# A change to a kernel

A Trainium2 kernel in raw Bass. Each change is traced through the code before it is run; then its result is given, and at the end why.

## The inputs

From the reference program:

~~~python
kernel_name = 'mk_prb_d1_jaxref_r8_7cb9b8'
~~~

The reference program's inputs, by name, type and shape:

~~~text
L0_attn_x: float32 [32, 256, 128]
L0_attn_nm_w1: float32 [128, 128]
L0_attn_nm_b1: float32 [128]
L0_attn_nm_w2: float32 [128, 128]
L0_attn_nm_b2: float32 [128]
L0_attn_q_w: float32 [128, 128]
L0_attn_q_b: float32 [128]
L0_attn_k_w: float32 [128, 128]
L0_attn_k_b: float32 [128]
L0_attn_v_w: float32 [128, 128]
L0_attn_v_b: float32 [128]
L0_ffn_gate_w: float32 [16, 128]
L0_ffn_expert_bias: float32 [16]
L0_ffn_w_gate: float32 [16, 128, 128]
L0_ffn_w_up: float32 [16, 128, 128]
L0_ffn_w_down: float32 [16, 128, 128]
L0_ffn_shared_gate_w: float32 [128, 128]
L0_ffn_shared_up_w: float32 [128, 128]
L0_ffn_shared_down_w: float32 [128, 128]
~~~

## The kernel

This version passes the check below. Parts that the changes do not touch are left out, as marked.

~~~python
from contextlib import ExitStack
import concourse.bass as bass
from concourse import mybir
F32 = mybir.dt.float32
F32R = mybir.dt.float32r
BF16 = mybir.dt.bfloat16
ALU = mybir.AluOpType
ACT = mybir.ActivationFunctionType
AX = mybir.AxisListType
P = 128
SEQ = 256
SEQS = 32
T = 512
TILES = T // P
NB = T // SEQ
GROUPS = SEQS * SEQ // T
E = 16
TOPK = 8
STEPS = E + 1
HALF = 32
WIN = P + HALF
EPS = 1e-5
ROUTE_SCALE = 2.826
SCALE = float(P) ** -0.5
MASKED = -1e30
TAKEN = -3e38
CHUNK = 4
NCHUNK = E // CHUNK
# ... lines 29 to 34 stand in the diff
NH = 4
EARLY = 8
def hbuf(par, s):
    p = par * STEPS + s
    return NH - 1 if p == 2 * STEPS - 1 else p % (NH - 1)
def hdist(par, s):
# ... lines 41 to 47 stand in the diff
            return ctx.enter_context(nc.sbuf_tensor(name, shape, dt))
        def pb(name):
            return ctx.enter_context(nc.psum_tensor(name, [P, T], F32))
# ... lines 51 to 66 stand in the diff
        stats = sb("stats", [P, TILES, 6])
        mv = sb("mv", [P, TILES, 2])
        var_eps = sb("var_eps", [P, TILES])
        rstd = sb("rstd", [P, TILES])
        xn = sb("xn", [P, TILES, P])
        xn_t = [[sb(f"xn_hi{i}", [P, T], F32R), sb(f"xn_lo{i}", [P, T], F32R)] for i in range(2)]
# ... lines 73 to 87 stand in the diff
        score = sb("score", [P, TILES, E])
        select = sb("select", [P, TILES, E])
        top8 = sb("top8", [P, TILES, TOPK])
        rest = sb("rest", [P, TILES, E])
        weight = sb("weight", [P, TILES, E])
        wsum = sb("wsum", [P, TILES])
        winv = sb("winv", [P, TILES])
        comb = sb("comb", [P, TILES, 2 * E])
        comb_t = sb("comb_t", [E, T])
        comb_b = sb("comb_b", [P, E, T])
        silu = [sb(f"silu{i}", [P, T]) for i in range(2)]
        silu_c = [sb(f"silu_c{i}", [P, T]) for i in range(2)]
        h_t = [[sb(f"h_hi{i}", [P, T], F32R), sb(f"h_lo{i}", [P, T], F32R)] for i in range(NH)]
        ps_g = [pb(f"ps_g{i}") for i in range(2)]
        ps_u = [pb(f"ps_u{i}") for i in range(2)]
        ps_y = pb("ps_y")
        bank = [pb(f"bank{i}") for i in range(3)]
        score_bank = [bank[2], bank[1]]
        s_watt_in = sem("watt_loaded")
        s_ebias_in = sem("ebias_loaded")
        s_expw_in = [sem(f"expw_loaded{i}") for i in range(len(EXPW))]
        s_xin = [sem(f"x_loaded{i}") for i in range(2)]
        s_xres = [sem(f"xres_loaded{i}") for i in range(2)]
# ... lines 111 to 123 stand in the diff
        s_g = sem("gate_prod_ready")
        s_u = sem("up_prod_ready")
        s_silu = sem("silu_ready")
        s_silu_c = sem("silu_c_ready")
        s_h = sem("h_ready")
        s_h_hi = sem("h_hi_ready")
        s_h_lo = sem("h_lo_ready")
        s_down = sem("down_done")
        s_y_out = sem("y_evacuated")
# ... lines 133 to 141 stand in the diff
        block = ctx.enter_context(nc.Block())
        def program(prologue, slot, finish):
            prologue()
            for g in range(GROUPS):
                for s in range(STEPS):
                    slot(g, g % 2, s)
            finish()
        def first(g):
            return g == 0
        def last(g, ahead=0):
            return g >= GROUPS - 1 - ahead
        def after(g, par, s):
            return (g, par, s + 1) if s + 1 < STEPS else (g + 1, 1 - par, 0)
        def before(g, par, s, k=1):
            return (g, par, s - k) if s >= k else (g - 1, 1 - par, STEPS + s - k)
        def flat(t):
            return t[:].rearrange("p a d -> p (a d)")
        def halves(b):
            return b[:].rearrange("p (t c) -> p t c", t=2)[:, :, 0:WIN]
        @block.sync
        def _(sp):
            def load_x(g, par):
                sp.dma_start(xin[par][:], x[g * T:(g + 1) * T, :].rearrange("(a p) d -> p a d", p=P))\
                    .then_inc(s_xin[par], 16)
            def load_res(g, par):
                sp.dma_start(xres[par][:], x_t[:, g * T:(g + 1) * T]).then_inc(s_xres[par], 16)
            def store_y(g, par):
                sp.wait_ge(s_y_out, g + 1)
                sp.dma_start(out_t[:, g * T:(g + 1) * T], xres[par][:]).then_inc(s_stored[par], 16)
            def store_comb(g, par):
                sp.wait_ge(S["comb_t"], g + 1)
                sp.dma_start(c_dram[par * E:(par + 1) * E, :], comb_t[:]).then_inc(s_comb_st[par], 16)
                sp.wait_ge(s_comb_st[par], 8 * (g + (2 - par)))
            def spread(g, par, c, fresh):
                if not fresh:
                    sp.wait_ge(s_silu_c, E * (g - 1) + CHUNK * (c + 1))
                sp.dma_start(comb_b[:, c * CHUNK:(c + 1) * CHUNK, :],
                             c_dram[par * E + c * CHUNK:par * E + (c + 1) * CHUNK, :]
                             .rearrange("(o e) t -> o e t", o=1)
                             .to_broadcast([P, CHUNK, T])).then_inc(s_comb_b[c], 16)
            def prologue():
                load_x(0, 0)
                sp.dma_start(att_raw[:], watt).then_inc(s_watt_in, 16)
                sp.dma_start(ebias[:], expert_bias.to_broadcast([P, E])).then_inc(s_ebias_in, 16)
# ... lines 186 to 191 stand in the diff
                for c in range(NCHUNK):
                    spread(0, 0, c, True)
            def slot(g, par, s):
                if s == 3:
                    if not first(g):
                        store_y(g - 1, 1 - par)
                    if not last(g):
                        if not first(g):
                            sp.wait_ge(s_stored[1 - par], 8 * (g - 1 + (1 + par)))
                        load_res(g + 1, 1 - par)
                    if not last(g, 1):
                        sp.wait_ge(S["xn"], g + 1)
# ... lines 204 to 208 left out
            def finish():
                store_y(GROUPS - 1, (GROUPS - 1) % 2)
                sp.wait_ge(s_stored[0], 16 * GROUPS // 2)
                sp.wait_ge(s_stored[1], 16 * GROUPS // 2)
            program(prologue, slot, finish)
        @block.tensor
        def _(pe):
            mm = nc.tensor.matmul
            def project(dst, w, parts):
                for n, (a, b) in enumerate(PAIRS3):
                    done = mm(dst[:], att_w[a][:, w, :], parts[b][:], start=n == 0, stop=n == 2)
                return done
            def turn(dst, src):
                for a in range(TILES):
                    done = nc.tensor.transpose(dst[:, a * P:(a + 1) * P], src[:, a * P:(a + 1) * P], ident[:])
                return done
            def gate(par):
                for a in range(TILES):
                    for n in range(2):
                        done = mm(bank[0][:, a * 2 * E:(a + 1) * 2 * E], xn_t[par][n][:, a * P:(a + 1) * P],
                                  gate_w[:], start=n == 0, stop=n == 1)
                done.then_inc(S["gate_mm"], 1)
            def comb_turn(dst):
                for a in range(TILES):
                    done = nc.tensor.transpose(dst[0:2 * E, a * P:(a + 1) * P], comb[:, a, :], ident[:])
                done.then_inc(S["comb_tp"], 1)
            def scores(seq):
                dst = score_bank[seq]
# ... lines 237 to 246 stand in the diff
                for kb in range(2):
                    for t in range(2):
                        c = kb * (SEQ - (P - HALF)) + t * P
                        done = nc.tensor.transpose(dst[:, c:c + P],
                                                   prob_n[:, 2 * seq + t, kb * P:(kb + 1) * P], ident[:])
                done.then_inc(S[f"pt{seq}"], 1)
# ... lines 253 to 262 stand in the diff
                if first(g):
                    if s < EARLY:
                        pe.wait_ge(s_expw, s + 1)
                    else:
                        pe.wait_ge(s_expw_late, s + 1 - EARLY)
                if not first(g) or s >= 2:
                    pe.wait_ge(s_silu, step - 1)
                for n, (a, b) in enumerate(PAIRS3):
                    done = mm(ps_g[i][:], exp_w[a][:, s, 0:P], xn_t[par][b][:], start=n == 0, stop=n == 2)
                done.then_inc(s_g, 1)
            def up_proj(g, par, s):
                step = g * STEPS + s
                i = (par + s) % 2
                if not first(g) or s >= 2:
                    pe.wait_ge(s_h_lo, step - 1)
                for n, (a, b) in enumerate(PAIRS3):
                    done = mm(ps_u[i][:], exp_w[a][:, s, P:2 * P], xn_t[par][b][:], start=n == 0, stop=n == 2)
                done.then_inc(s_u, 1)
            def down(g, par, s):
                step = g * STEPS + s
                if s == 0 and not first(g):
                    pe.wait_ge(s_y_out, g)
                pe.wait_ge(s_h_lo, step + 1)
                i = hbuf(par, s)
                for n, (a, b) in enumerate(PAIRS3):
                    done = mm(ps_y[:], exp_w[a][:, s, 2 * P:3 * P], h_t[i][b][:],
                              start=s == 0 and n == 0, stop=s == STEPS - 1 and n == 2,
# ... lines 290 to 346 stand in the diff
                    comb_turn(bank[1])
                if s == 13 and more:
                    hid_proj(g + 1, 1 - par)
# ... lines 350 to 372 stand in the diff
                if not (last(g) and s == STEPS - 1):
                    gate_proj(*after(g, par, s))
                att_early(g, par, s)
                if not first(g) or s >= LAG:
                    down(*before(g, par, s, LAG))
                att_late(g, par, s)
                up_proj(g, par, s)
                if s == 7:
# ... lines 381 to 386 stand in the diff
        @block.scalar
        def _(act):
            A = nc.scalar.activation
            def expw_hi(s):
                for i, (lo, hi) in enumerate(EXPW):
                    if s == lo:
                        act.wait_ge(s_expw_in[i], 16)
                A(exp_w[0][:, s, :], exp_raw[:, s, :], ACT.Copy).then_inc(s_expw_hi, 1)
            def xn_hi(g, par):
                act.wait_ge(S["xn_tp"], g + 1)
                A(xn_t[par][0][:], bank[1][:], ACT.Copy).then_inc(S["xn_hi"], 1)
            def gate_exp(g):
                act.wait_ge(S["gate_s"], g + 1)
                A(flat(gate_e), flat(gate_s), ACT.Exp, scale=-1.0).then_inc(S["gate_e"], 1)
            def comb_out(g, par):
# ... lines 402 to 431 stand in the diff
                A(silu[i][:], ps_g[i][:], ACT.Silu).then_inc(s_silu, 1)
            def h_hi(g, par, s):
                step = g * STEPS + s
                d = hdist(par, s)
                act.wait_ge(s_h, step + 1)
                if not first(g) or s >= d:
                    act.wait_ge(s_down, step - d + 1)
                A(h_t[hbuf(par, s)][0][:], ps_u[(par + s) % 2][:], ACT.Copy).then_inc(s_h_hi, 1)
            def prologue():
                act.wait_ge(s_watt_in, 16)
# ... lines 442 to 459 stand in the diff
            def att(g, par, s):
                more = not last(g)
# ... lines 462 to 468 stand in the diff
                    if more:
                        gate_exp(g + 1)
# ... lines 471 to 490 stand in the diff
                else:
                    h_hi(*before(g, par, s))
                if s == 6:
                    prob_exp(g, 1)
                if not (last(g) and s == STEPS - 1):
                    gate_silu(*after(g, par, s))
                att(g, par, s)
            def finish():
                h_hi(GROUPS - 1, (GROUPS - 1) % 2, STEPS - 1)
            program(prologue, slot, finish)
        @block.vector
        def _(dve):
            V = nc.vector
            def expw_lo(s):
                dve.wait_ge(s_expw_hi, s + 1)
                V.tensor_tensor(exp_w[1][:, s, :], exp_raw[:, s, :], exp_w[0][:, s, :].bitcast(F32),
                                ALU.subtract).then_inc(s_expw_late, 1)
            def moments(g, par):
                dve.wait_ge(s_xin[par], 8 * (g + (2 - par)))
                for a in range(TILES):
                    done = V.bn_stats(stats[:, a, :], xin[par][:, a, :])
                done.then_inc(S["bn"], 1)
            def variance(g):
                dve.wait_ge(S["bn"], g + 1)
                for a in range(TILES):
                    done = V.bn_aggr(mv[:, a, :], stats[:, a, :])
                done.then_inc(S["aggr"], 1)
                dve.wait_ge(S["aggr"], g + 1)
                V.tensor_scalar(var_eps[:], mv[:, :, 1], EPS, None, ALU.add).then_inc(S["var_eps"], 1)
            def normalise(g, par):
                dve.wait_ge(S["rstd"], g + 1)
                for a in range(TILES):
                    done = V.tensor_scalar(xn[:, a, :], xin[par][:, a, :], mv[:, a, 0:1],
                                           rstd[:, a:a + 1], ALU.subtract, ALU.mult)
                done.then_inc(S["xn"], 1)
            def xn_lo(g, par):
                dve.wait_ge(S["xn_hi"], g + 1)
                V.tensor_tensor(xn_t[par][1][:], bank[1][:], xn_t[par][0][:].bitcast(F32), ALU.subtract)\
                    .then_inc(S["xn_lo"], 1)
            def gate_sum(g):
                dve.wait_ge(S["gate_mm"], g + 1)
                both = bank[0][:, 0:TILES * 2 * E].rearrange("p (a n e) -> p a n e", a=TILES, n=2)
                V.tensor_reduce(gate_s[:], both.rearrange("p a n e -> p a e n"), AX.X, ALU.add)\
                    .then_inc(S["gate_s"], 1)
            def route_scores(g):
                dve.wait_ge(S["gate_e"], g + 1)
                V.tensor_scalar(gate_1[:], gate_e[:], 1.0, None, ALU.add).then_inc(S["gate_1"], 1)
                dve.wait_ge(S["gate_1"], g + 1)
                V.reciprocal(score[:], gate_1[:]).then_inc(S["score"], 1)
                dve.wait_ge(S["score"], g + 1)
                V.tensor_tensor(select[:], score[:], ebias[:].rearrange("p (o e) -> p o e", o=1)
                                .to_broadcast([P, TILES, E]), ALU.add).then_inc(S["select"], 1)
            def route_max(g):
                dve.wait_ge(S["select"], g + 1)
                for a in range(TILES):
                    done = V.max(top8[:, a, :], select[:, a, :])
                done.then_inc(S["top8"], 1)
            def route_match(g):
                dve.wait_ge(S["top8"], g + 1)
                for a in range(TILES):
                    done = V.match_replace(out=rest[:, a, :], in_to_replace=top8[:, a, :],
                                           in_values=select[:, a, :], imm_value=TAKEN)
                done.then_inc(S["rest"], 1)
            def route_sum(g):
                dve.wait_ge(S["rest"], g + 1)
                V.scalar_tensor_tensor(out=weight[:], in0=rest[:], scalar=TAKEN, in1=score[:],
                                       op0=ALU.is_equal, op1=ALU.mult).then_inc(S["weight"], 1)
                dve.wait_ge(S["weight"], g + 1)
                V.tensor_reduce(wsum[:], weight[:], AX.X, ALU.add).then_inc(S["wsum"], 1)
            def route_weights(g):
                dve.wait_ge(S["wsum"], g + 1)
                V.reciprocal(winv[:], wsum[:]).then_inc(S["winv"], 1)
                dve.wait_ge(S["winv"], g + 1)
                V.scalar_tensor_tensor(out=comb[:, :, 0:E], in0=weight[:], scalar=ROUTE_SCALE,
                                       in1=winv[:].rearrange("p (a o) -> p a o", o=1)
                                       .to_broadcast([P, TILES, E]),
                                       op0=ALU.mult, op1=ALU.mult).then_inc(S["comb"], 1)
            def hid_lo(g):
                dve.wait_ge(S["hid"], g + 1)
# ... lines 570 to 601 stand in the diff
                route_match(0)
# ... lines 603 to 620 stand in the diff
                V.reciprocal(row_inv[:, n], row_sum[:, n]).then_inc(S[f"inv{seq}"], 1)
                dve.wait_ge(S[f"inv{seq}"], g + 1)
                for t in range(2):
                    c = t * (P - HALF)
                    done = V.tensor_scalar(prob_n[:, 2 * seq + t, c:c + WIN], prob[:, 2 * seq + t, :],
                                           row_inv[:, 2 * seq + t:2 * seq + t + 1], None, ALU.mult)
# ... lines 627 to 634 stand in the diff
                if first(g) and 0 < s <= STEPS - EARLY:
                    expw_lo(s + EARLY - 1)
# ... lines 637 to 643 stand in the diff
                    row_max(g, 0)
                if s == 5 and more:
                    gate_sum(g + 1)
                if s == 6:
                    if more:
                        route_scores(g + 1)
                    normalise_probs(g, 0)
                if s == 7 and more:
                    route_max(g + 1)
                if s == 8:
                    normalise_probs(g, 1)
                    if more:
                        route_match(g + 1)
                if s == 9:
                    if more:
                        route_sum(g + 1)
                    prob_lo(g, 0)
                if s == 10:
# ... lines 662 to 671 stand in the diff
                    if more2:
# ... lines 673 to 680 stand in the diff
                dve.wait_ge(s_u, step + 1)
                if s == 0:
                    dve.wait_ge(s_silu, step + 1)
                else:
                    dve.wait_ge(s_silu_c, g * E + s)
                src = silu[i] if s == 0 else silu_c[i]
                V.tensor_tensor(ps_u[i][:], src[:], ps_u[i][:], ALU.mult).then_inc(s_h, 1)
            def h_lo(g, par, s):
# ... lines 689 to 691 left out
                V.tensor_tensor(t[1][:], ps_u[(par + s) % 2][:], t[0][:].bitcast(F32), ALU.subtract)\
                    .then_inc(s_h_lo, 1)
            def slot(g, par, s):
                some = not first(g) or s > 0
                if s == 3 and not first(g):
# ... lines 697 to 704 left out
            def finish():
                h_prod(GROUPS - 1, (GROUPS - 1) % 2, STEPS - 1)
                h_lo(GROUPS - 1, (GROUPS - 1) % 2, STEPS - 1)
                finish_group(GROUPS - 1, (GROUPS - 1) % 2)
            program(prologue, slot, finish)
        @block.gpsimd
        def _(pool):
            G = nc.gpsimd
            def expw_lo(s):
                pool.wait_ge(s_expw_hi, s + 1)
                G.tensor_tensor(exp_w[1][:, s, :], exp_raw[:, s, :], exp_w[0][:, s, :].bitcast(F32),
                                ALU.subtract).then_inc(s_expw, 1)
            def inverse_std(g):
                pool.wait_ge(S["var_eps"], g + 1)
                G.tensor_tensor(rstd[:], var_eps[:], power[:], ALU.pow).then_inc(S["rstd"], 1)
# ... lines 720 to 731 stand in the diff
                                           channel_multiplier=-1)
                done.then_inc(s_const1, 1)
                pool.wait_ge(s_const1, 1)
                for t in range(2):
                    done = G.affine_select(out=mask[:, t, :], in_=mask[:, t, :], compare_op=ALU.is_ge,
                                           fill=MASKED, base=HALF * (1 + t), pattern=[[-1, WIN]],
                                           channel_multiplier=1)
                done.then_inc(s_const, 1)
# ... lines 740 to 743 left out
            def slot(g, par, s):
                g1, par1, s1 = after(g, par, s)
                if s1 > 0:
# ... lines 747 to 750 left out
                    G.tensor_tensor(silu_c[i][:], silu[i][:], comb_b[:, s1 - 1, :], ALU.mult).then_inc(s_silu_c, 1)
# ... lines 752 to 756 left out
def kernel(**inputs):
    import numpy as np
    import concourse.bacc as bacc
    from concourse.bass_utils import run_bass_kernel_spmd
    a = {k: np.asarray(v) for k, v in inputs.items()}
    x = a["L0_attn_x"].reshape(SEQS * SEQ, P)
    col = lambda n: a[n].reshape(-1, 1)
    gate = np.concatenate([a["L0_ffn_shared_gate_w"][None], a["L0_ffn_w_gate"]]).transpose(2, 0, 1)
    up = np.concatenate([a["L0_ffn_shared_up_w"][None], a["L0_ffn_w_up"]]).transpose(2, 0, 1)
    down = np.concatenate([a["L0_ffn_shared_down_w"][None], a["L0_ffn_w_down"]]).transpose(2, 0, 1)
    arrays = {
        "x": np.ascontiguousarray(x), "x_t": np.ascontiguousarray(x.T),
        "watt": np.ascontiguousarray(np.concatenate([
# ... lines 770 to 775 stand in the diff
    nc = bacc.Bacc("TRN2", target_bir_lowering=False, num_devices=1)
    args = [nc.dram_tensor(n, v.shape, F32, kind="ExternalInput").ap() for n, v in arrays.items()]
    out_t = nc.dram_tensor("out_t", (P, SEQS * SEQ), F32, kind="ExternalOutput").ap()
    c_dram = nc.dram_tensor("c_dram", (2 * E, T), F32, kind="Internal").ap()
    layer(nc, *args, out_t, c_dram)
    r = run_bass_kernel_spmd(nc, [arrays], core_ids=[0])
    return np.ascontiguousarray(r.results[0]["out_t"].T).reshape(SEQS, SEQ, P)
~~~

## The check

Each version is built for the chip and then run in the instruction-level simulator with its race detector on. The run must end, and the outputs must be finite and agree with the reference within bounds. A version can fail by a data race, a semaphore race, a deadlock, NaN or inf, wrong values, a read of memory that it has not written, or a refusal by the build. The simulator fills memory that was never written with NaN and refuses most reads of bytes that still belong to an earlier tile.

## Change 1, to the kernel above

~~~diff
--- before.py
+++ after.py
@@ -29,6 +29,8 @@
 PAIRS3 = [(0, 0), (0, 1), (1, 0)]
 EXPW = [(0, 2), (2, 7), (7, 12), (12, STEPS)]
 W1, W2T, QKV, GATE = 0, P, 2 * P, 5 * P
+QT, KT = 0, P
+M_V, M_A, M_B, M_VEC = 0, P, 2 * P, 3 * P
 B1, B2, QB, KB, VB = (5 * P + E + n for n in range(5))
 PACKED = 5 * P + E + 5
 LAG = 3
@@ -41,7 +43,7 @@
     p = par * STEPS + s
     order = [hbuf(0, n) for n in range(2 * STEPS)]
     return next(d for d in range(1, 2 * STEPS + 1) if order[(p - d) % (2 * STEPS)] == order[p])
-def layer(nc, x, x_t, watt, expert_bias, wexp, out_t, c_dram):
+def layer(nc, x, x_t, watt, watt_t, expert_bias, wexp, out_t, c_dram):
     ctx = ExitStack()
     with ctx:
         def sb(name, shape, dt=F32):
@@ -51,16 +53,17 @@
         def sem(name):
             return ctx.enter_context(nc.semaphore(name))
         att_raw = sb("att_raw", [P, PACKED])
-        att_m = sb("att_m", [P, 3 * P])
-        att_w = [sb("att_w_hi", [P, 4, P], F32R), sb("att_w_lo", [P, 4, P], F32R)]
+        att_t = sb("att_t", [P, 2 * P])
+        att_w = [sb("att_w_hi", [P, 3, P], F32R), sb("att_w_lo", [P, 3, P], F32R)]
+        chain = sb("chain", [P, 2, P])
+        key_row = sb("key_row", [P, P])
+        vecs = sb("vecs", [P, 8])
         gate_w = sb("gate_w2", [P, 2 * E], F32R)
-        bqkv = sb("bqkv", [P, 3])
         ebias = sb("ebias", [P, E])
         exp_raw = sb("exp_raw", [P, STEPS, 3 * P])
         exp_w = [sb("exp_w_hi", [P, STEPS, 3 * P], F32R), sb("exp_w_lo", [P, STEPS, 3 * P], F32R)]
         ident = sb("ident", [P, P])
-        ident_b = sb("ident_b", [P, P], BF16)
-        mask = sb("mask", [P, 2, WIN], BF16)
+        mask = sb("mask", [P, 2, WIN])
         power = sb("power", [P, TILES])
         xin = [sb(f"xin{i}", [P, TILES, P]) for i in range(2)]
         xres = [sb(f"xres{i}", [P, T]) for i in range(2)]
@@ -73,15 +76,18 @@
         hid = sb("hid", [P, T])
         hid_t = [sb("hid_hi", [P, T], F32R), sb("hid_lo", [P, T], F32R)]
         q_t = [sb("q_hi", [P, T], F32R), sb("q_lo", [P, T], F32R)]
-        k_t = [sb("k_hi", [P, T], F32R), sb("k_lo", [P, T], F32R)]
-        v_t = sb("v_t", [P, T])
-        v_nat = [sb("v_hi", [P, TILES, P], F32R), sb("v_lo", [P, TILES, P], F32R)]
+        hid_n = [sb("hid_n_hi", [P, TILES, P], F32R), sb("hid_n_lo", [P, TILES, P], F32R)]
+        z_t = [sb("z_hi", [P, T], F32R), sb("z_lo", [P, T], F32R)]
+        key_prod = sb("key_prod", [P, P])
+        key_term = sb("key_term", [P, TILES])
+        score_max = sb("score_max", [P, TILES])
+        full_max = sb("full_max", [P, TILES])
         neg_max = sb("neg_max", [P, TILES])
         row_sum = sb("row_sum", [P, TILES])
         row_inv = sb("row_inv", [P, TILES])
         prob = sb("prob", [P, TILES, WIN])
         prob_n = sb("prob_n", [P, TILES, SEQ])
-        p_t = [sb("p_hi", [P, NB, 2, WIN], F32R), sb("p_lo", [P, NB, 2, WIN], F32R)]
+        p_t = [sb("p_hi", [P, NB, 2, SEQ], F32R), sb("p_lo", [P, NB, 2, WIN], F32R)]
         gate_s = sb("gate_s", [P, TILES, E])
         gate_e = sb("gate_e", [P, TILES, E])
         gate_1 = sb("gate_1", [P, TILES, E])
@@ -111,13 +117,24 @@
         s_const0 = sem("const_cleared")
         s_const1 = sem("const_band_low")
         s_const = sem("const_ready")
-        s_merge = sem("merged_weights_mm")
-        s_attm = sem("merged_weights_ready")
+        s_wt_in = sem("transposed_weights_loaded")
+        s_merge = sem("value_weights_mm")
+        s_qk_mm = sem("query_key_mm")
+        s_qk = sem("query_key_ready")
+        s_side_mm = sem("score_weights_side_mm")
+        s_side = sem("score_weights_side_ready")
+        s_score_mm = sem("score_weights_mm")
+        s_row = sem("key_row_ready")
         s_attw_hi = sem("attw_hi_ready")
         s_attw = sem("attw_ready")
+        s_scw_hi = sem("score_weights_hi_ready")
+        s_scw = sem("score_weights_ready")
+        s_vec1 = sem("bias_vectors_ready")
+        s_vec2 = sem("folded_vectors_ready")
+        s_const2 = sem("probs_cleared")
         s_gatew_hi = sem("gatew_hi_ready")
         s_gatew = sem("gatew_ready")
-        s_bqkv = sem("bqkv_ready")
+        s_vec3 = sem("score_bias_ready")
         s_expw_hi = sem("expw_hi_ready")
         s_expw = sem("expw_ready")
         s_expw_late = sem("expw_late_ready")
@@ -133,9 +150,9 @@
         s_stored = [sem(f"y_stored{i}") for i in range(2)]
         names = """bn aggr var_eps rstd xn xn_tp xn_hi xn_lo gate_mm gate_s gate_e
             gate_1 score select top8 rest weight wsum winv comb comb_tp comb_t
-            hid_mm hid hid_hi hid_lo q_mm q_hi q_lo k_mm k_hi k_lo v_mm v_t v_tp v_hi v_lo
-            sc0 sc1 nmax0 nmax1 exp0 exp1 inv0 inv1 pn0 pn1 pt0 pt1
-            p0_hi p0_lo p1_hi p1_lo pv""".split()
+            hid_mm hid hid_hi hid_lo q_mm q_hi q_lo hid_tp hn_hi hn_lo key_term
+            sc0 sc1 smax0 smax1 fmax0 fmax1 nmax0 nmax1 exp0 exp1 inv0 inv1 pn0 pn1 pt0 pt1
+            p0_hi p0_lo p1_hi p1_lo pv z_hi z_lo""".split()
         S = {n: sem(n) for n in names}
         s_comb_st = [sem(f"comb_stored{i}") for i in range(2)]
         s_comb_b = [sem(f"comb_b_loaded{i}") for i in range(NCHUNK)]
@@ -186,6 +203,7 @@
                 for i, (lo, hi) in enumerate(EXPW):
                     sp.dma_start(exp_raw[:, lo:hi, :], wexp[:, lo:hi, :]).then_inc(s_expw_in[i], 16)
                     if i == 0:
+                        sp.dma_start(att_t[:], watt_t).then_inc(s_wt_in, 16)
                         load_x(1, 1)
                 load_res(0, 0)
                 store_comb(0, 0)
@@ -237,10 +255,9 @@
                 for t in range(2):
                     q0 = seq * SEQ + t * P
                     k0 = seq * SEQ + t * (P - HALF)
-                    o = dst[:, t * SEQ:t * SEQ + WIN]
                     for n, (a, b) in enumerate(PAIRS3):
-                        mm(o, q_t[a][:, q0:q0 + P], k_t[b][:, k0:k0 + WIN], start=n == 0, stop=False)
-                    done = mm(o, ident_b[:], mask[:, t, :], start=False, stop=True)
+                        done = mm(dst[:, t * SEQ:t * SEQ + WIN], q_t[a][:, q0:q0 + P], hid_t[b][:, k0:k0 + WIN],
+                                  start=n == 0, stop=n == 2)
                 done.then_inc(S[f"sc{seq}"], 1)
             def turn_probs(seq):
                 dst = score_bank[seq]
@@ -253,10 +270,16 @@
             def attend(seq):
                 for kb in range(2):
                     col = seq * SEQ + kb * (P - HALF)
-                    for a, b in PAIRS3:
-                        done = mm(ps_y[:, col:col + WIN], v_nat[a][:, seq * 2 + kb, :],
-                                  p_t[b][:, seq, kb, :], start=False, stop=False, skip_group_check=True)
+                    for n, (a, b) in enumerate(PAIRS3):
+                        wide = SEQ if kb == 0 and n == 0 else WIN
+                        done = mm(bank[2][:, col:col + wide], hid_n[a][:, seq * 2 + kb, :],
+                                  p_t[b][:, seq, kb, 0:wide], start=kb == 0 and n == 0, stop=kb == 1 and n == 2,
+                                  skip_group_check=True)
                 return done
+            def value_proj(g):
+                pe.wait_ge(S["z_lo"], g + 1)
+                for a, b in PAIRS3:
+                    mm(ps_y[:], att_w[a][:, 2, :], z_t[b][:], start=False, stop=False, skip_group_check=True)
             def gate_proj(g, par, s):
                 step = g * STEPS + s
                 i = (par + s) % 2
@@ -290,57 +313,72 @@
                               skip_group_check=True)
                 done.then_inc(s_down, 1)
             def hid_proj(g, par):
-                if not first(g):
-                    pe.wait_ge(S["v_lo"], g)
+                pe.wait_ge(S["gate_s"], g + 1)
                 project(bank[0], 0, xn_t[par]).then_inc(S["hid_mm"], 1)
             def q_proj(g):
                 pe.wait_ge(S["hid_lo"], g + 1)
-                if not first(g):
-                    pe.wait_ge(S["comb_t"], g + 1)
+                pe.wait_ge(S["comb_t"], g + 1)
                 project(bank[1], 1, hid_t).then_inc(S["q_mm"], 1)
-            def k_proj(g):
+            def hid_turn(g):
                 pe.wait_ge(S["hid_lo"], g + 1)
-                project(bank[0], 2, hid_t).then_inc(S["k_mm"], 1)
+                turn(bank[0], hid).then_inc(S["hid_tp"], 1)
             def prologue():
+                w2t = att_raw[:, W2T:W2T + P]
                 pe.wait_ge(s_watt_in, 16)
-                mm(bank[2][:, 0:3 * P], att_raw[:, W2T:W2T + P], att_raw[:, QKV:QKV + 3 * P],
-                   start=True, stop=True)
+                mm(bank[2][:, M_V:M_V + P], w2t, att_raw[:, QKV + 2 * P:QKV + 3 * P], start=True, stop=True)
                 for n in range(3):
-                    done = mm(bank[2][:, 3 * P + n:3 * P + n + 1], att_raw[:, QKV + n * P:QKV + (n + 1) * P],
+                    done = mm(bank[2][:, M_VEC + n:M_VEC + n + 1], att_raw[:, QKV + n * P:QKV + (n + 1) * P],
                               att_raw[:, B2:B2 + 1], start=True, stop=True)
                 done.then_inc(s_merge, 1)
                 pe.wait_ge(s_const, 1)
                 pe.wait_ge(S["xn"], 1)
                 turn(bank[1], flat(xn)).then_inc(S["xn_tp"], 1)
+                pe.wait_ge(s_wt_in, 16)
+                mm(bank[2][:, M_A:M_A + P], att_t[:, KT:KT + P], att_t[:, QT:QT + P], start=True, stop=True)\
+                    .then_inc(s_qk_mm, 1)
                 pe.wait_ge(s_gatew, 1)
                 pe.wait_ge(S["xn_lo"], 1)
                 gate(0)
+                pe.wait_ge(s_qk, 1)
+                pe.wait_ge(s_vec1, 1)
+                mm(bank[2][:, M_B:M_B + P], chain[:, 0, :], w2t, start=True, stop=True)
+                mm(bank[2][:, M_VEC + 4:M_VEC + 5], att_t[:, KT:KT + P], vecs[:, 0:1], start=True, stop=True)
+                mm(bank[2][:, M_VEC + 5:M_VEC + 6], att_t[:, QT:QT + P], vecs[:, 1:2], start=True, stop=True)
+                mm(bank[2][:, M_VEC + 6:M_VEC + 7], vecs[:, 0:1].to_broadcast([P, P]), vecs[:, 1:2],
+                   start=True, stop=True).then_inc(s_side_mm, 1)
                 pe.wait_ge(s_attw, 1)
-                pe.wait_ge(S["gate_s"], 1)
                 hid_proj(0, 0)
-                pe.wait_ge(s_bqkv, 1)
+                pe.wait_ge(s_side, 1)
+                pe.wait_ge(s_vec2, 1)
+                mm(bank[2][:, M_A:M_A + P], w2t, chain[:, 1, :], start=True, stop=True)
+                mm(bank[2][:, M_VEC + 7:M_VEC + 8], w2t, vecs[:, 4:5], start=True, stop=True)
+                mm(bank[2][:, M_B:M_B + P], vecs[:, 5:6].to_broadcast([P, P]), w2t, start=True, stop=True)\
+                    .then_inc(s_score_mm, 1)
                 pe.wait_ge(S["comb"], 1)
-                comb_turn(bank[2])
+                comb_turn(bank[1])
+                pe.wait_ge(s_scw, 1)
                 q_proj(0)
-                k_proj(0)
+                hid_turn(0)
             def att_early(g, par, s):
                 more = not last(g)
                 if s == 1 and more:
                     pe.wait_ge(S["xn"], g + 2)
                     pe.wait_ge(S["q_lo"], g + 1)
                     turn(bank[1], flat(xn)).then_inc(S["xn_tp"], 1)
+                if s == 3:
+                    if first(g):
+                        pe.wait_ge(s_row, 1)
+                    else:
+                        pe.wait_ge(S["z_lo"], g)
+                    pe.wait_ge(S["q_lo"], g + 1)
+                    scores(0)
                 if s == 4 and more:
                     pe.wait_ge(S["xn_lo"], g + 2)
+                    pe.wait_ge(S["hn_lo"], g + 1)
+                    pe.wait_ge(S["key_term"], g + 1)
                     gate(1 - par)
                 if s == 5:
                     scores(1)
-                if s == 7:
-                    if more:
-                        pe.wait_ge(S["gate_s"], g + 2)
-                    project(bank[0], 3, hid_t).then_inc(S["v_mm"], 1)
-                if s == 10:
-                    pe.wait_ge(S["v_t"], g + 1)
-                    turn(bank[0], v_t).then_inc(S["v_tp"], 1)
                 if s == 12 and more:
                     pe.wait_ge(S["comb"], g + 2)
                     pe.wait_ge(S["p1_lo"], g + 1)
@@ -350,23 +388,20 @@
                 if s == 15 and more:
                     q_proj(g + 1)
                 if s == 16 and more:
-                    k_proj(g + 1)
+                    hid_turn(g + 1)
             def att_late(g, par, s):
-                if s == 3:
-                    if not first(g):
-                        pe.wait_ge(S["p0_lo"], g)
-                    pe.wait_ge(S["k_lo"], g + 1)
-                    scores(0)
+                if s == 0 and not first(g):
+                    value_proj(g - 1)
                 if s == 9:
                     pe.wait_ge(S["pn1"], g + 1)
                     turn_probs(1)
                 if s == 13:
-                    pe.wait_ge(S["v_lo"], g + 1)
+                    pe.wait_ge(S["hn_lo"], g + 1)
                     pe.wait_ge(S["p0_lo"], g + 1)
                     attend(0)
                 if s == 14:
                     pe.wait_ge(S["p1_lo"], g + 1)
-                    attend(1)
+                    attend(1).then_inc(S["pv"], 1)
             def slot(g, par, s):
                 if first(g) and s == 0:
                     gate_proj(g, par, s)
@@ -381,6 +416,7 @@
                     pe.wait_ge(S["pn0"], g + 1)
                     turn_probs(0)
             def finish():
+                value_proj(GROUPS - 1)
                 for s in range(STEPS - LAG, STEPS):
                     down(GROUPS - 1, (GROUPS - 1) % 2, s)
             program(prologue, slot, finish)
@@ -402,30 +438,32 @@
                 act.wait_ge(S["comb_tp"], g + 1)
                 if not first(g):
                     act.wait_ge(s_comb_st[1 - par], 8 * (g - 1 + (1 + par)))
-                src = bank[2] if first(g) else bank[1]
-                A(comb_t[:], src[0:E, :], ACT.Copy).then_inc(S["comb_t"], 1)
+                A(comb_t[:], bank[1][0:E, :], ACT.Copy).then_inc(S["comb_t"], 1)
             def hid_relu(g):
                 act.wait_ge(S["hid_mm"], g + 1)
                 A(hid[:], bank[0][:], ACT.Relu, bias=att_raw[:, B1:B1 + 1]).then_inc(S["hid"], 1)
                 A(hid_t[0][:], bank[0][:], ACT.Relu, bias=att_raw[:, B1:B1 + 1]).then_inc(S["hid_hi"], 1)
             def q_hi(g):
                 if first(g):
-                    act.wait_ge(s_bqkv, 1)
+                    act.wait_ge(s_vec3, 1)
                 act.wait_ge(S["q_mm"], g + 1)
-                A(q_t[0][:], bank[1][:], ACT.Identity, bias=bqkv[:, 0:1]).then_inc(S["q_hi"], 1)
-            def k_hi(g):
-                act.wait_ge(S["k_mm"], g + 1)
-                A(k_t[0][:], bank[0][:], ACT.Identity, bias=bqkv[:, 1:2]).then_inc(S["k_hi"], 1)
+                A(q_t[0][:], bank[1][:], ACT.Identity, bias=vecs[:, 7:8]).then_inc(S["q_hi"], 1)
+            def hid_n_hi(g):
+                act.wait_ge(S["hid_tp"], g + 1)
+                A(flat(hid_n[0]), bank[0][:], ACT.Copy).then_inc(S["hn_hi"], 1)
+            def z_hi(g):
+                act.wait_ge(S["pv"], g + 1)
+                A(z_t[0][:], bank[2][:], ACT.Copy).then_inc(S["z_hi"], 1)
             def prob_exp(g, seq):
                 act.wait_ge(S[f"nmax{seq}"], g + 1)
                 for t in range(2):
                     n = 2 * seq + t
-                    done = A(prob[:, n, :], score_bank[seq][:, t * SEQ:t * SEQ + WIN], ACT.Exp,
-                             bias=neg_max[:, n:n + 1], accum_out=row_sum[:, n:n + 1])
+                    done = A(prob[:, n, :], prob[:, n, :], ACT.Exp, bias=neg_max[:, n:n + 1],
+                             accum_out=row_sum[:, n:n + 1])
                 done.then_inc(S[f"exp{seq}"], 1)
             def prob_hi(g, seq):
                 act.wait_ge(S[f"pt{seq}"], g + 1)
-                A(p_t[0][:, seq, :, :], halves(score_bank[seq]), ACT.Copy).then_inc(S[f"p{seq}_hi"], 1)
+                A(p_t[0][:, seq, :, 0:WIN], halves(score_bank[seq]), ACT.Copy).then_inc(S[f"p{seq}_hi"], 1)
             def gate_silu(g, par, s):
                 i = (par + s) % 2
                 act.wait_ge(s_g, g * STEPS + s + 1)
@@ -442,18 +480,23 @@
                 A(gate_w[:, 0:E], att_raw[:, GATE:GATE + E], ACT.Copy).then_inc(s_gatew_hi, 1)
                 A(att_w[0][:, 0, :], att_raw[:, W1:W1 + P], ACT.Copy)
                 act.wait_ge(s_merge, 1)
-                A(att_m[:, 0:P], bank[2][:, 0:P], ACT.Copy, scale=SCALE)
-                A(att_m[:, P:3 * P], bank[2][:, P:3 * P], ACT.Copy).then_inc(s_attm, 1)
-                act.wait_ge(s_attm, 1)
-                A(att_w[0][:, 1:4, :].rearrange("p a d -> p (a d)"), att_m[:], ACT.Copy).then_inc(s_attw_hi, 1)
+                A(att_w[0][:, 2, :], bank[2][:, M_V:M_V + P], ACT.Copy).then_inc(s_attw_hi, 1)
                 xn_hi(0, 0)
+                act.wait_ge(s_qk_mm, 1)
+                A(chain[:, 0, :], bank[2][:, M_A:M_A + P], ACT.Copy, scale=SCALE).then_inc(s_qk, 1)
                 for s in range(0, 2):
                     expw_hi(s)
                 gate_exp(0)
+                act.wait_ge(s_side_mm, 1)
+                A(chain[:, 1, :], bank[2][:, M_B:M_B + P], ACT.Copy).then_inc(s_side, 1)
                 hid_relu(0)
-                for s in range(2, 6):
+                act.wait_ge(s_score_mm, 1)
+                A(att_w[0][:, 1, :], bank[2][:, M_A:M_A + P], ACT.Copy).then_inc(s_scw_hi, 1)
+                A(key_row[:], bank[2][:, M_B:M_B + P], ACT.Copy).then_inc(s_row, 1)
+                for s in range(2, 5):
                     expw_hi(s)
                 comb_out(0, 0)
+                expw_hi(5)
                 q_hi(0)
                 for s in range(6, EARLY):
                     expw_hi(s)
@@ -462,7 +505,7 @@
                 if first(g) and s + EARLY < STEPS:
                     expw_hi(s + EARLY)
                 if s == 0:
-                    k_hi(g)
+                    hid_n_hi(g)
                 if s == 1 and more:
                     xn_hi(g + 1, 1 - par)
                 if s == 5:
@@ -471,20 +514,16 @@
                     prob_exp(g, 0)
                 if s == 7:
                     prob_hi(g, 0)
-                if s == 8:
-                    act.wait_ge(S["v_mm"], g + 1)
-                    A(v_t[:], bank[0][:], ACT.Copy).then_inc(S["v_t"], 1)
                 if s == 9:
                     prob_hi(g, 1)
-                if s == 10:
-                    act.wait_ge(S["v_tp"], g + 1)
-                    A(flat(v_nat[0]), bank[0][:], ACT.Copy).then_inc(S["v_hi"], 1)
                 if s == 12 and more:
                     comb_out(g + 1, 1 - par)
                 if s == 13 and more:
                     hid_relu(g + 1)
-                if s == 15 and more:
-                    q_hi(g + 1)
+                if s == 15:
+                    z_hi(g)
+                    if more:
+                        q_hi(g + 1)
             def slot(g, par, s):
                 if first(g) and s == 0:
                     gate_silu(g, par, s)
@@ -570,32 +609,51 @@
                 dve.wait_ge(S["hid_hi"], g + 1)
                 V.tensor_tensor(hid_t[1][:], hid[:], hid_t[0][:].bitcast(F32), ALU.subtract)\
                     .then_inc(S["hid_lo"], 1)
-            def low_half(name, b, t, n, g):
-                dve.wait_ge(S[f"{name}_hi"], g + 1)
-                V.scalar_tensor_tensor(out=t[1][:], in0=b[:], scalar=bqkv[:, n:n + 1], in1=t[0][:].bitcast(F32),
-                                       op0=ALU.add, op1=ALU.subtract).then_inc(S[f"{name}_lo"], 1)
+            def q_lo(g):
+                dve.wait_ge(S["q_hi"], g + 1)
+                V.scalar_tensor_tensor(out=q_t[1][:], in0=bank[1][:], scalar=vecs[:, 7:8],
+                                       in1=q_t[0][:].bitcast(F32), op0=ALU.add, op1=ALU.subtract)\
+                    .then_inc(S["q_lo"], 1)
+            def hid_n_lo(g):
+                dve.wait_ge(S["hn_hi"], g + 1)
+                V.tensor_tensor(flat(hid_n[1]), bank[0][:], flat(hid_n[0]).bitcast(F32), ALU.subtract)\
+                    .then_inc(S["hn_lo"], 1)
+                if first(g):
+                    dve.wait_ge(s_row, 1)
+                    dve.wait_ge(s_vec2, 1)
+                for a in range(TILES):
+                    done = V.tensor_tensor_reduce(
+                        out=key_prod[:], in0=bank[0][:, a * P:(a + 1) * P], in1=key_row[:], scale=1.0,
+                        scalar=vecs[:, 6:7], op0=ALU.mult, op1=ALU.add, accum_out=key_term[:, a:a + 1])
+                done.then_inc(S["key_term"], 1)
+            def z_lo(g):
+                dve.wait_ge(S["z_hi"], g + 1)
+                V.tensor_tensor(z_t[1][:], bank[2][:], z_t[0][:].bitcast(F32), ALU.subtract).then_inc(S["z_lo"], 1)
             def prologue():
                 V.memset(comb[:], 0.0)
                 V.memset(prob_n[:], 0.0)
+                V.memset(p_t[0][:, :, 0, WIN:SEQ].bitcast(F32), 0.0).then_inc(s_const2, 1)
                 moments(0, 0)
                 variance(0)
                 dve.wait_ge(s_gatew_hi, 1)
                 V.tensor_tensor(gate_w[:, E:2 * E], att_raw[:, GATE:GATE + E], gate_w[:, 0:E].bitcast(F32),
                                 ALU.subtract).then_inc(s_gatew, 1)
                 normalise(0, 0)
-                dve.wait_ge(s_attm, 1)
-                V.tensor_scalar(bqkv[:, 0:1], bank[2][:, 3 * P:3 * P + 1], att_raw[:, QB:QB + 1], SCALE,
+                dve.wait_ge(s_attw_hi, 1)
+                V.tensor_scalar(vecs[:, 0:1], bank[2][:, M_VEC:M_VEC + 1], att_raw[:, QB:QB + 1], SCALE,
                                 ALU.add, ALU.mult)
-                V.tensor_tensor(bqkv[:, 1:3], bank[2][:, 3 * P + 1:3 * P + 3], att_raw[:, KB:VB + 1], ALU.add)\
-                    .then_inc(s_bqkv, 1)
+                V.tensor_tensor(vecs[:, 1:3], bank[2][:, M_VEC + 1:M_VEC + 3], att_raw[:, KB:VB + 1], ALU.add)\
+                    .then_inc(s_vec1, 1)
                 xn_lo(0, 0)
-                dve.wait_ge(s_attw_hi, 1)
                 V.tensor_tensor(att_w[1][:, 0, :], att_raw[:, W1:W1 + P], att_w[0][:, 0, :].bitcast(F32),
                                 ALU.subtract)
-                V.tensor_tensor(att_w[1][:, 1:4, :].rearrange("p a d -> p (a d)"), att_m[:],
-                                att_w[0][:, 1:4, :].rearrange("p a d -> p (a d)").bitcast(F32),
+                V.tensor_tensor(att_w[1][:, 2, :], bank[2][:, M_V:M_V + P], att_w[0][:, 2, :].bitcast(F32),
                                 ALU.subtract).then_inc(s_attw, 1)
                 gate_sum(0)
+                dve.wait_ge(s_side, 1)
+                V.tensor_copy(vecs[:, 4:5], bank[2][:, M_VEC + 4:M_VEC + 5])
+                V.tensor_scalar(vecs[:, 5:6], bank[2][:, M_VEC + 5:M_VEC + 6], SCALE, None, ALU.mult)
+                V.tensor_copy(vecs[:, 6:7], bank[2][:, M_VEC + 6:M_VEC + 7]).then_inc(s_vec2, 1)
                 dve.wait_ge(s_ebias_in, 16)
                 route_scores(0)
                 route_max(0)
@@ -603,18 +661,37 @@
                 route_sum(0)
                 route_weights(0)
                 hid_lo(0)
+                dve.wait_ge(s_row, 1)
+                dve.wait_ge(s_scw_hi, 1)
+                V.tensor_copy(vecs[:, 7:8], bank[2][:, M_VEC + 7:M_VEC + 8]).then_inc(s_vec3, 1)
+                V.tensor_tensor(att_w[1][:, 1, :], bank[2][:, M_A:M_A + P], att_w[0][:, 1, :].bitcast(F32),
+                                ALU.subtract).then_inc(s_scw, 1)
                 moments(1, 1)
                 variance(1)
-                low_half("q", bank[1], q_t, 0, 0)
+                q_lo(0)
             def finish_group(g, par):
                 dve.wait_ge(s_down, (g + 1) * STEPS)
                 dve.wait_ge(s_xres[par], 8 * (g + (2 - par)))
-                V.scalar_tensor_tensor(out=xres[par][:], in0=ps_y[:], scalar=bqkv[:, 2:3], in1=xres[par][:],
+                V.scalar_tensor_tensor(out=xres[par][:], in0=ps_y[:], scalar=vecs[:, 2:3], in1=xres[par][:],
                                        op0=ALU.add, op1=ALU.add).then_inc(s_y_out, 1)
             def row_max(g, seq):
                 dve.wait_ge(S[f"sc{seq}"], g + 1)
-                V.tensor_reduce(neg_max[:, 2 * seq:2 * seq + 2], halves(score_bank[seq]), AX.X, ALU.max,
-                                negate=True).then_inc(S[f"nmax{seq}"], 1)
+                if first(g):
+                    dve.wait_ge(s_const, 1)
+                n = slice(2 * seq, 2 * seq + 2)
+                for t in range(2):
+                    done = V.tensor_tensor_reduce(
+                        out=prob[:, 2 * seq + t, :], in0=score_bank[seq][:, t * SEQ:t * SEQ + WIN],
+                        in1=mask[:, t, :], scale=1.0, scalar=TAKEN, op0=ALU.add, op1=ALU.max,
+                        accum_out=score_max[:, 2 * seq + t:2 * seq + t + 1])
+                done.then_inc(S[f"smax{seq}"], 1)
+                dve.wait_ge(S[f"smax{seq}"], g + 1)
+                dve.wait_ge(S["key_term"], g + 1)
+                V.tensor_tensor(full_max[:, n], score_max[:, n], key_term[:, n], ALU.add)\
+                    .then_inc(S[f"fmax{seq}"], 1)
+                dve.wait_ge(S[f"fmax{seq}"], g + 1)
+                V.tensor_tensor(neg_max[:, n], key_term[:, n], full_max[:, n], ALU.subtract)\
+                    .then_inc(S[f"nmax{seq}"], 1)
             def normalise_probs(g, seq):
                 n = slice(2 * seq, 2 * seq + 2)
                 dve.wait_ge(S[f"exp{seq}"], g + 1)
@@ -627,8 +704,8 @@
                 done.then_inc(S[f"pn{seq}"], 1)
             def prob_lo(g, seq):
                 dve.wait_ge(S[f"p{seq}_hi"], g + 1)
-                V.tensor_tensor(p_t[1][:, seq, :, :], halves(score_bank[seq]), p_t[0][:, seq, :, :].bitcast(F32),
-                                ALU.subtract).then_inc(S[f"p{seq}_lo"], 1)
+                V.tensor_tensor(p_t[1][:, seq, :, :], halves(score_bank[seq]),
+                                p_t[0][:, seq, :, 0:WIN].bitcast(F32), ALU.subtract).then_inc(S[f"p{seq}_lo"], 1)
             def att(g, par, s):
                 more = not last(g)
                 more2 = not last(g, 1)
@@ -637,7 +714,7 @@
                 if s == 0 and more:
                     normalise(g + 1, 1 - par)
                 if s == 1:
-                    low_half("k", bank[0], k_t, 1, g)
+                    hid_n_lo(g)
                 if s == 2 and more:
                     xn_lo(g + 1, 1 - par)
                 if s == 4:
@@ -662,10 +739,6 @@
                     if more:
                         route_weights(g + 1)
                     prob_lo(g, 1)
-                if s == 11:
-                    dve.wait_ge(S["v_hi"], g + 1)
-                    V.tensor_tensor(flat(v_nat[1]), bank[0][:], flat(v_nat[0]).bitcast(F32), ALU.subtract)\
-                        .then_inc(S["v_lo"], 1)
                 if s == 12 and more2:
                     moments(g + 2, par)
                 if s == 14:
@@ -673,8 +746,10 @@
                         variance(g + 2)
                     if more:
                         hid_lo(g + 1)
-                if s == 16 and more:
-                    low_half("q", bank[1], q_t, 0, g + 1)
+                if s == 16:
+                    z_lo(g)
+                    if more:
+                        q_lo(g + 1)
             def h_prod(g, par, s):
                 step = g * STEPS + s
                 i = (par + s) % 2
@@ -720,12 +795,10 @@
             def prologue():
                 G.memset(power[:], -0.5)
                 G.memset(ident[:], 0.0)
-                G.memset(ident_b[:], 0.0)
                 G.memset(mask[:], 0.0).then_inc(s_const0, 1)
                 pool.wait_ge(s_const0, 1)
-                for m in (ident, ident_b):
-                    G.affine_select(out=m[:], in_=m[:], compare_op=ALU.not_equal, fill=1.0, base=0,
-                                    pattern=[[-1, P]], channel_multiplier=1)
+                G.affine_select(out=ident[:], in_=ident[:], compare_op=ALU.not_equal, fill=1.0, base=0,
+                                pattern=[[-1, P]], channel_multiplier=1)
                 for t in range(2):
                     done = G.affine_select(out=mask[:, t, :], in_=mask[:, t, :], compare_op=ALU.is_ge,
                                            fill=MASKED, base=HALF * (1 - t), pattern=[[1, WIN]],
@@ -770,6 +843,7 @@
             a["L0_attn_nm_w1"], a["L0_attn_nm_w2"].T, a["L0_attn_q_w"], a["L0_attn_k_w"], a["L0_attn_v_w"],
             a["L0_ffn_gate_w"].T, col("L0_attn_nm_b1"), col("L0_attn_nm_b2"), col("L0_attn_q_b"),
             col("L0_attn_k_b"), col("L0_attn_v_b")], axis=1)),
+        "watt_t": np.ascontiguousarray(np.concatenate([a["L0_attn_q_w"].T, a["L0_attn_k_w"].T], axis=1)),
         "expert_bias": np.ascontiguousarray(a["L0_ffn_expert_bias"].reshape(1, E)),
         "wexp": np.ascontiguousarray(np.concatenate([gate, up, down], axis=2)),
     }
~~~

### Trace

1. Hunks in order.
- Constants QT, KT, M_V, M_A, M_B, M_VEC; `layer` gains `watt_t`.
- SBUF: `att_t`, `chain`, `key_row`, `vecs` new; `att_w` has 3 slices; `mask` becomes fp32; `ident_b`, `bqkv`, `att_m` go.
- `hid_n`, `z_t`, `key_prod`, `key_term`, `score_max`, `full_max` new; `p_hi` widens to SEQ.
- New semaphores, including `s_const2`; k and v names go.
- SP loads `att_t`.
- `scores` uses `hid_t` as keys, with no mask matmul.
- `attend` writes bank[2]; `value_proj` adds into `ps_y`.
- PE prologue runs a weight chain in bank[2]; `hid_turn` replaces `k_proj`; `scores(0)` moves to `att_early`.
- ACT: `hid_n_hi`, `z_hi`, in-place `prob_exp`, prologue copies.
- DVE: `q_lo`, `hid_n_lo`, `z_lo`, a new memset, three-stage `row_max`.
- Pool drops `ident_b`; the host adds `watt_t` after `watt`, matching the signature.

2. Space. Added per partition: `att_t` 1024, `chain` 1024, `key_row` 512, `z_t` 4096, `key_prod` 512, `p_hi` 4·96·4 = 1536, `mask` 640, small tiles about 100: about 9440 bytes. Removed: `att_m` 1536, `att_w` 1024, `ident_b` 256, `k_t` 4096, `v_t` 2048: 8960. Growth is about 0.5 KiB, so the sum is skipped.

3. Prologue, first half of the bank[2] chain. Can PE write bank[2] while ACT or DVE reads it? The Trainium skill, PSUM — Partial Sum Buffer, states that two engines on one bank and quadrant collide even on disjoint columns, so all of bank[2] counts as one unit.
- The `s_merge` matmuls come first. ACT waits `s_merge`, copies M_V and raises `s_attw_hi`.
- DVE waits `s_attw_hi` and reads M_VEC into `vecs[:, 0:3]`. `normalise(0, 0)` precedes this, so S["xn"] rises before these reads.
- PE then does `turn(bank[1], flat(xn))`, waits only `s_wt_in`, and issues `mm(bank[2][:, M_A:M_A + P], att_t KT, att_t QT)`. Its waits so far are `s_watt_in`, `s_const`, S["xn"] and `s_wt_in`.
- None of these follows ACT's M_V copy, nor DVE's reads that end in `s_vec1`. `s_vec1` is waited on only later, after `gate(0)`.
- DVE later reads `bank[2][:, M_V:M_V + P]` for `att_w[1][:, 2, :]`, after `xn_lo(0, 0)`. That waits S["xn_hi"], which follows `xn_tp`, raised before the M_A matmul. Nothing ties that read to `s_qk_mm`.
The bytes differ (128..255 written; 0..127 and 384..386 read), but the bank is shared and the accesses are unordered.

4. More of the same bank.
- ACT's `chain[:, 0, :]` copy of M_A waits `s_qk_mm` only. DVE's M_V read follows `xn_hi`, and ACT issues the chain copy right after `xn_hi`. ACT and DVE can thus read bank[2] at once; the same page counts read against read as a collision.
- The side matmuls into M_B and M_VEC+4..6 wait `s_qk` and `s_vec1`. `pe.wait_ge(s_attw, 1)` comes after them, so DVE's M_V read is also unordered with these writes. `gate(0)` waits S["xn_lo"], which DVE raises before that read.
Unordered pairs therefore lie in bank[2] before the first slot.

5. Second half of the chain. After `s_side_mm`, ACT copies M_B and raises `s_side`. DVE waits `s_side`, reads M_VEC+4..6 and raises `s_vec2`. PE waits both before rewriting M_A and M_B. DVE's later reads wait `s_row` and `s_scw_hi`. `scores(0)` at g = 0 waits `s_row` and S["q_lo"] ≥ 1; `q_proj(0)` waited `s_scw` earlier. This part is ordered.

6. The new memset. `V.memset(p_t[0][:, :, 0, WIN:SEQ].bitcast(F32), 0.0).then_inc(s_const2, 1)`: no printed line waits on `s_const2`. It waits S["hn_lo"] and S["p0_lo"], both raised by later DVE instructions. DVE's queue is strict FIFO, and DVE itself waits S["bn"], raised by instructions after the memset, so a chain exists through later completions. The write goes to an F32R tile through an F32 view; the Trainium skill does not say whether the build accepts that ahead of an F32R matmul read.

7. `attend` numbers. seq 0: kb 0, n 0 writes 0..255 with start; n 1, 2 add on 0..159; kb 1 has col 96 and adds on 96..255. seq 1 starts at 256, clears the bank's bits but keeps data in 0..255, and writes 256..511. Columns 160..255 of the wide read are the memset zeros. `z_hi` waits S["pv"] and reads 512 written columns. `attend(0)` waits `p0_lo`, the last reader of bank[2]. `scores(0)` of g ≥ 1 waits S["z_lo"] ≥ g. These counts agree.

8. `value_proj(g - 1)` at s = 0 of g. With LAG = 3, `down` at that slot is step 14 of g − 1, so the `ps_y` group is open; steps 15 and 16 follow, and `s_down` reaching (g)·17 covers it, as matmuls complete in order. `z_lo(g-1)` runs in DVE slot 16 and needs `z_hi` from ACT slot 15, which needs `pv` from PE slot 14: no cycle. At the end `finish` calls `value_proj(15)` before steps 14..16. The next `z_hi` overwrites `z_t[0]` only after S["pv"], raised after that `value_proj`.

9. bank[0]. `hid_turn` waits `hid_lo`, after `hid_relu`. `hid_n_hi` at s = 0, `hid_n_lo` at s = 1, then `gate` at s = 4 waits `hn_lo` and `key_term`. `hid_proj(g+1)` at s = 13 waits S["gate_s"] ≥ g + 2. In `hid_n_lo` four reductions write the same `key_prod` with no wait between them: a same-engine write-after-write on scratch bytes, met at g = 0, s = 1, later than step 3.

10. `row_max` and reuse. `prob` is rewritten by DVE, the engine that read it last in `normalise_probs`; PE waits `pn0` and `pn1` before it issues the next group's `scores`, and `row_max` waits `sc0` or `sc1`, which orders the rewrite. `prob_exp` waits `nmax`, which follows `smax`. `turn_probs(0)` waits `pn0`, after the bank[2] read. `neg_max` = key_term − (max + key_term), which is −max up to rounding, and a row constant cancels in the softmax. Each new instruction has at most one PSUM input. `hid_t` is rewritten by `hid_relu(g+1)` after `hid_mm`, which PE raises after `scores(1)`.

11. Score algebra. chain0 = SCALE·Wk·Wqᵀ in stored orientation; chain1 = chain0ᵀ·w2t; the merged weight is w2tᵀ·chain1, so the query side meets Wq and the key side Wk, consistent with the old `w2tᵀ·QKV` merge. `vecs[:, 7]` = w2tᵀ·(Wk·bq) is the key-dependent term. The value weight and bias are unchanged. No value error shows.

12. Weighing. Apart from the repeated `key_prod` write, the loop's waits, counts and values hold. The first fault lies in the prologue: the M_A matmul writes bank[2] with no order against ACT's and DVE's reads of that bank, the side matmuls with none against DVE's M_V read, and ACT and DVE read it unordered as well. The missing order holds on every schedule. Second comes the repeated `key_prod` write; a build refusal of the F32 view memset is possible but unsupported by printed lines. If the detector judged by bytes alone the version could pass. The forecast is a PSUM bank conflict reported as a data race.

Verdict before the run: it fails with a data race (chance of passing: 42 in 100).

### Result

The version failed with a data race.

~~~text
PsumBankConflict: PSUM bank conflict (core 0): PE WRITE(bank2) and the earlier Activation READ(bank2) both use PSUM bank 7, partitions 0-31, and nothing orders them: the earlier instruction is Activation instruction #3 and engine PE is only synchronized with Activation instructions through #1.
Prior Instruction I-4923 : ACT Activation wait:S[value_weights_mm]>=1 out=[dt.float32r@att_w_hi_set+256:[[384, 128], [1, 128]]] in=[dt.float32@bank2_set:[[512, 128], [1, 128]], 0, 1, 0] func=ActivationFunctionType.Copy  update:S[attw_hi_ready]++1
Current Instruction I-339 :  PE Matmult wait:S[transposed_weights_loaded]>=16 out=[dt.float32@bank2_set+128:[[512, 128], [1, 128]]] in=[dt.float32@att_t_set:[[256, 128], [1, 128]], dt.float32@att_t_set+128:[[256, 128], [1, 128]]] start_tensor_calc=True stop_tensor_calc=True tile_size=(128, 128) tile_position=(0, 0)  update:S[query_key_mm]++1
~~~

## Trying a fix

Step 3 found it: I-339 is the M_A matmul, PSUM bank 7 is `bank[2]`, and I-4923, Activation #3, is the M_V copy, beyond PE's #1. Waiting `s_attw` before M_A orders that copy and DVE's reads, which also closes step 4's pairs.

~~~diff
--- before.py
+++ after.py
@@ -335,4 +335,5 @@
                 turn(bank[1], flat(xn)).then_inc(S["xn_tp"], 1)
                 pe.wait_ge(s_wt_in, 16)
+                pe.wait_ge(s_attw, 1)
                 mm(bank[2][:, M_A:M_A + P], att_t[:, KT:KT + P], att_t[:, QT:QT + P], start=True, stop=True)\
                     .then_inc(s_qk_mm, 1)
@@ -347,5 +348,4 @@
                 mm(bank[2][:, M_VEC + 6:M_VEC + 7], vecs[:, 0:1].to_broadcast([P, P]), vecs[:, 1:2],
                    start=True, stop=True).then_inc(s_side_mm, 1)
-                pe.wait_ge(s_attw, 1)
                 hid_proj(0, 0)
                 pe.wait_ge(s_side, 1)
~~~

`s_attw` is raised after DVE's last M_V read, and DVE waited `s_attw_hi` before. Its chain needs only `xn_hi` and thus `xn_tp`, which PE raises before the moved wait, so no cycle forms. The ACT copy into `chain` then follows DVE's reads through `s_qk_mm`. No count or space changes. The unwaited rewrites of `key_prod` remain the main risk of a hidden second fault; the other bank hand-overs look ordered. Chance of passing: 77 in 100.

The patched version failed with a data race.

~~~text
RaceCondition: Single-core race (core 0)
WRITE(key_prod) without proper synchronization with prior op WRITE(key_prod) which is DVE instruction #62, but this WRITE is only synchronized with DVE instructions through #53.
Prior Instruction I-6822 : DVE TENSOR_TENSOR_REDUCE wait:S[folded_vectors_ready]>=1 out=[dt.float32@key_prod_set:[[128, 128], [1, 128]], dt.float32@key_term_set:[[4, 128], [1, 1]]] in=[dt.float32@bank0_set:[[512, 128], [1, 128]], dt.float32@key_row_set:[[128, 128], [1, 128]], dt.float32@vecs_set+6:[[8, 128], [1, 1]], 1] isa_opcode=174 verify=True op_name=TENSOR_TENSOR_REDUCE rd1_en=True subdim=0 shape=CustomDveShape.TTSS imm2=0.0 row=1 perf_max=0 stateful=False 
[cut]
~~~

### A second try, on top of the first

The first fault is gone: the bank conflict no longer shows, and a second one that it hid does, which step 9 named. I-6822, DVE #62, carries the `s_vec2` wait and output offset 0 of `key_term`, so it is the a = 0 reduction of `hid_n_lo` at g = 0. A later write of `key_prod` is synchronized only through #53; its instruction lines are cut, and by the code it is the a = 1 reduction. The loop has four writes to `out=key_prod[:]` with no wait between them, and program order on DVE does not count as completion. Nothing reads `key_prod`, so each reduction can have its own slice. Across groups the DVE wait on S["key_term"] in `row_max` already orders rewrites. Waiting between reductions would change S["key_term"] counts at several places.

~~~diff
--- before.py
+++ after.py
@@ -79,5 +79,5 @@
         hid_n = [sb("hid_n_hi", [P, TILES, P], F32R), sb("hid_n_lo", [P, TILES, P], F32R)]
         z_t = [sb("z_hi", [P, T], F32R), sb("z_lo", [P, T], F32R)]
-        key_prod = sb("key_prod", [P, P])
+        key_prod = sb("key_prod", [P, TILES, P])
         key_term = sb("key_term", [P, TILES])
         score_max = sb("score_max", [P, TILES])
@@ -624,5 +624,5 @@
                 for a in range(TILES):
                     done = V.tensor_tensor_reduce(
-                        out=key_prod[:], in0=bank[0][:, a * P:(a + 1) * P], in1=key_row[:], scale=1.0,
+                        out=key_prod[:, a, :], in0=bank[0][:, a * P:(a + 1) * P], in1=key_row[:], scale=1.0,
                         scalar=vecs[:, 6:7], op0=ALU.mult, op1=ALU.add, accum_out=key_term[:, a:a + 1])
                 done.then_inc(S["key_term"], 1)
~~~

Four disjoint slices remove the overlap within a group, and S["key_term"] orders the next group's rewrites. `row_max` already writes separate `prob` slices and separate `score_max` columns. The tile grows by 1536 bytes per partition; the printed tiles add up to roughly 198 KiB against about 208 usable, so it should fit. Semaphore counts stay. What remains is a third fault in later slots, such as a loop hand-over or numerics not yet reached by a run. Chance of passing: 80 in 100.

The patched version passed the check.

The run confirms both repairs together, in the simulator and not on a chip; the first patch alone did not pass, though its run no longer showed the bank conflict. The patch cures both faults. It makes the `M_A` matmul wait also for `xn_lo(0, 0)`, which does not touch `bank[2]`, and it takes 1536 more bytes per partition. The first try's "needs only `xn_hi`" leaves out `s_attw_hi` and S["rstd"]; neither needs `M_A`, so no cycle forms. The second try's reason against waiting between the reductions is false: such waits could use a semaphore of their own and leave the S["key_term"] counts alone.

## Why change 1 failed

The rule is step 3's, from the Trainium skill, PSUM — Partial Sum Buffer: bank and quadrant decide, not columns. Before the change TensorE wrote bank[2] in one burst; ScalarE's copies followed through `s_merge`, VectorE's reads for `bqkv` through `s_attm`, and `comb_turn(bank[2])` came after `s_bqkv`. Second rule, by the check: two VectorE writes to the same bytes need a wait that covers the first one's completion, or an explicit drain, between them. Nothing reads `key_prod`, so no output depends on the order of these writes. On a chip, overlapping accesses to the bank raise a collision error and mostly give the reader wrong data.

The trace in hindsight. Step 3 decided the first failure. Step 9 named the second, the repeated `key_prod` write, and step 12 ranked it second, as the runs bore out. The patched version orders the further pairs of step 4 as well, but no run reported them by themselves. The doubt of step 6 is settled for the build: it accepted the memset through the F32 view. The doubt of step 12 is settled too: the first message judges PSUM by bank and partitions, not by columns. Step 12 is wrong that a detector judging by bytes alone could have passed the version, since the `key_prod` writes share their bytes. Step 2 formed no space total, but the patched version fits with 1536 bytes more. Step 10's ordering of `prob` rested partly on slot lines not printed.

To carry over. When a raw Bass change packs several results into different columns of one PSUM bank, list every engine's access to that bank and quadrant, and find what orders each pair from two different engines, reads against reads included. Disjoint columns in one bank and quadrant do not protect. Give repeated scratch outputs of VectorE separate bytes, a wait or an explicit drain, even if nothing reads them.
